# A change to a kernel

A Trainium2 kernel in Tile. Each change is traced through the code before it is run; then its result is given, and at the end why.

## The inputs

From the reference program:

~~~python
kernel_name = 'mk_adaln_ffn_d1_seqx_r2_d1fd78'
~~~

The reference program's inputs, by name, type and shape:

~~~text
x: float32 [8, 512, 1024]
cond_2048: float32 [8, 1024]
L0_cond_Wq: float32 [512, 512]
L0_cond_Wk: float32 [512, 512]
L0_cond_Wv: float32 [512, 512]
L0_cond_b: float32 [1]
L0_ffn_weight: int8 [1024, 1024]
L0_ffn_w_scale: float32 [1024, 1]
L0_ffn_bias: float32 [1024]
~~~

## The kernel

This version passes the check below.

~~~python
import math
from contextlib import ExitStack
import concourse.bass as bass
import concourse.tile as tile
from concourse import mybir
from concourse.masks import make_identity
from concourse._compat import with_exitstack
F32 = mybir.dt.float32
F16 = mybir.dt.float16
BF = mybir.dt.bfloat16
I8 = mybir.dt.int8
I32 = mybir.dt.int32
F32R = mybir.dt.float32r
AF = mybir.ActivationFunctionType
ALU = mybir.AluOpType
AX = mybir.AxisListType
PSUM = bass.MemoryType.PSUM
P = 128
DH = 32
HG = P // DH
HALF = 512
NEG = 1e30
HIGH = 3.0e38
ROUND = 12582912.0
EPS = 1e-7
@with_exitstack
def kernel_body(
    ctx: ExitStack,
    tc: tile.TileContext,
    x: bass.AP,
    cond: bass.AP,
    condT: bass.AP,
    wqT: bass.AP,
    wkT: bass.AP,
    wvT: bass.AP,
    att_b: bass.AP,
    w8T: bass.AP,
    w_scale: bass.AP,
    bias: bass.AP,
    out: bass.AP,
):
    nc = tc.nc
    B, C, T = x.shape
    N = out.shape[2]
    NG = C // P
    NT = T // P
    NH = T // HALF
    HN = HALF // P
    n_groups = B * NG
    n_halves = n_groups * NH
    n_steps = n_halves * NT
    SG = NH * NT
    UH = HG * HN
    NOT_SUMMED = 2
    SCALE = 1.0 / math.sqrt(DH)
    const = ctx.enter_context(tc.tile_pool(name="const", bufs=1))
    xpool = ctx.enter_context(tc.tile_pool(name="x", bufs=5))
    mpool = ctx.enter_context(tc.tile_pool(name="mask", bufs=2))
    qkpool = ctx.enter_context(tc.tile_pool(name="qk", bufs=2))
    stack = ctx.enter_context(tc.tile_pool(name="stack", bufs=4))
    epool = ctx.enter_context(tc.tile_pool(name="e", bufs=3))
    small = ctx.enter_context(tc.tile_pool(name="small", bufs=2))
    work = ctx.enter_context(tc.tile_pool(name="work", bufs=1))
    ps_s = ctx.enter_context(tc.tile_pool(name="ps_s", bufs=2, space=PSUM))
    ps_m = ctx.enter_context(tc.tile_pool(name="ps_m", bufs=1, space=PSUM))
    ps_av = ctx.enter_context(tc.tile_pool(name="ps_av", bufs=1, space=PSUM))
    ps_job = ctx.enter_context(tc.tile_pool(name="ps_job", bufs=1, space=PSUM))
    early = ["projections"]
    def bank(name, dtype=F32, shape=(P, HALF)):
        if early[0] == "projections":
            return ps_s.tile(list(shape), dtype, tag="s", name=name)
        return ps_job.tile(list(shape), dtype, tag="job", name=name)
    x_sb = {}
    def load_x(b, c):
        x_sb[b, c] = xpool.tile([P, T], F32, tag="x", name=f"x_{b}_{c}")
        nc.sync.dma_start(x_sb[b, c], x[b, c * P : (c + 1) * P, :])
    w_qk = {}
    def load_w(i, which):
        cols = slice(i % NG * P, (i % NG + 1) * P)
        name, src = (("wq", wqT), ("wk", wkT))[which]
        w = const.tile([P, NG, P], F32, tag=name, name=f"{name}_{i}")
        nc.sync.dma_start(w, src[:, cols].rearrange("(c p) o -> p c o", p=P))
        w_qk[i, which] = w
    wv_sb = const.tile([P, NG, C], F32, tag="wv", name="wv")
    load_w(0, 0)
    load_x(0, 0)
    load_x(0, 1)
    nb = const.tile([P, 1], F32, tag="nb", name="nb")
    nc.sync.dma_start(nb, att_b[0].partition_broadcast(P))
    cT = const.tile([P, B, NT], F32, tag="cT", name="cT")
    nc.sync.dma_start(cT, condT)
    nc.vector.tensor_scalar(nb, nb, NEG, None, ALU.add)
    ident = const.tile([P, P], BF, tag="ident", name="ident")
    make_identity(nc, ident)
    ones_b = const.tile([P, P], BF, tag="ones_b", name="ones_b")
    nc.gpsimd.memset(ones_b, 1.0)
    ones_f = const.tile([P, DH], F32, tag="ones_f", name="ones_f")
    nc.gpsimd.memset(ones_f, 1.0)
    rounding = const.tile([P, 2], F32, tag="rounding", name="rounding")
    nc.gpsimd.memset(rounding[:, 0:1], ROUND)
    nc.gpsimd.memset(rounding[:, 1:2], -ROUND)
    parts = []
    for a in range(2):
        part = const.tile([P, HN, HG, DH], BF, tag=f"part{a}", name=f"part{a}")
        nc.gpsimd.memset(part, 0.0)
        parts.append(part)
    w8_sb = const.tile([P, NT, N], BF, tag="w8", name="w8_sb")
    ws_sb = const.tile([P, N], F32, tag="ws", name="ws_sb")
    bias_sb = const.tile([P, N], F32, tag="bias", name="bias_sb")
    def load_ffn():
        nc.sync.dma_start(ws_sb, w_scale[0].partition_broadcast(P))
        nc.sync.dma_start(bias_sb, bias[0].partition_broadcast(P))
        for k in range(NT):
            w8 = work.tile([P, N // 4], I32, tag=("o", "o16")[k % 2], name=f"w8raw_{k}")
            nc.sync.dma_start(w8, w8T[k * P : (k + 1) * P, :])
            nc.gpsimd.tensor_copy(w8_sb[:, k, :], w8.bitcast(I8))
    masks = {}
    def load_mask(b):
        raw = work.tile([P, T], F32, tag="xr", name=f"mask_{b}")
        nc.sync.dma_start(raw, cond[b].partition_broadcast(P))
        masks[b] = raw
    def prepare_mask(b, step):
        if step == 0:
            raw = masks[b]
            top = mpool.tile([P, 1], F32, tag="top", name=f"top_{b}")
            nc.vector.tensor_reduce(top, raw, AX.X, ALU.max)
            less = mpool.tile([P, 1], F32, tag="less", name=f"less_{b}")
            nc.vector.tensor_scalar(less, top, -1.0, None, ALU.mult)
            kbias = mpool.tile([P, NT], F32, tag="kbias", name=f"kbias_{b}")
            nc.vector.tensor_scalar(kbias, cT[:, b, :], top, nb, ALU.subtract, ALU.mult)
            row = mpool.tile([P, T], BF, tag="row", name=f"row_{b}")
            masks[b] = row, top, kbias, raw, less
        elif step == 1:
            _, _, _, raw, less = masks[b]
            nc.scalar.activation(raw, raw, AF.Identity, bias=less)
        else:
            row, _, _, raw, _ = masks[b]
            nc.scalar.activation(row, raw, AF.Copy, scale=nb)
    full = {}
    splits = {}
    def project(i, which, h, part):
        b, g = divmod(i, NG)
        name = "qk"[which]
        w = w_qk[i, which]
        cols = slice(h * HALF, (h + 1) * HALF)
        if part == 0:
            jobs[name] = bank(f"{name}ps_{i}_{h}")
        acc = jobs[name]
        for c in range(part * NG // 2, (part + 1) * NG // 2):
            nc.tensor.matmul(acc, w[:, c, :], x_sb[b, c][:, cols], start=(c == 0), stop=(c == NG - 1))
        if part == 0:
            return
        if h == 0:
            high = work.tile([P, T], F32R, tag=f"{name}h", name=f"{name}h_{i}")
            low = work.tile([P, T], F32R, tag=f"{name}l", name=f"{name}l_{i}")
            splits[i, which] = high, low
        high, low = splits[i, which]
        f = qkpool.tile([P, HALF], F32, tag=f"{name}{h}", name=f"{name}f_{i}_{h}")
        full[i, which, h] = f
        top = masks[b][1]
        for dst in (high[:, cols], f):
            if which == 0:
                nc.scalar.activation(dst, acc, AF.Copy, scale=top)
            else:
                nc.scalar.copy(dst, acc)
        def rest():
            if which == 0:
                nc.vector.scalar_tensor_tensor(
                    low[:, cols], acc, top, high[:, cols].bitcast(F32), ALU.mult, ALU.subtract
                )
            else:
                nc.vector.tensor_tensor(
                    low[:, cols], acc, high[:, cols].bitcast(F32), ALU.subtract
                )
        later.append(rest)
    v_sb = {}
    def project_v(i, h, part):
        b, g = divmod(i, NG)
        HK = NT // 2
        if part == 0:
            jobs["v"] = bank(f"vps_{i}_{h}", shape=(P, HK, P))
        if h == 0 and part == 0:
            v_sb[i] = work.tile([P, NT, P], F32, tag="v", name=f"v_{i}", bufs=2)
        acc = jobs["v"]
        for t in range(part * HK // 2, (part + 1) * HK // 2):
            k = h * HK + t
            for c in range(NG):
                nc.tensor.matmul(
                    acc[:, t, :],
                    x_sb[b, c][:, k * P : (k + 1) * P],
                    wv_sb[:, c, g * P : (g + 1) * P],
                    start=(c == 0),
                    stop=(c == NG - 1),
                )
        if part == 1:
            nc.scalar.copy(v_sb[i][:, h * HK : (h + 1) * HK, :], acc)
    stacks = {}
    def stack_head(i, j, which):
        order = ((0, 0, 1, 1), (0, 1, 0, 1))[which]
        high_low = splits[i, which]
        s = stack.tile([P, T], F32R, tag="qk"[which], name=f"{'qk'[which]}s_{i}_{j}")
        for a, part in enumerate(order):
            nc.sync.dma_start(
                s[a * DH : (a + 1) * DH, :].bitcast(F32),
                high_low[part][j * DH : (j + 1) * DH, :].bitcast(F32),
            )
        stacks[i, j, which] = s
    tops = {}
    def maxima(k):
        X, u = divmod(k, UH)
        i, h = divmod(X, NH)
        j, n = divmod(u, HN)
        q, kk = stacks[i, j, 0], stacks[i, j, 1]
        row = masks[i // NG][0]
        if u == 0:
            tops[X] = small.tile([P, HN, HG], F32, tag="tops", name=f"tops_{X}")
        pool, tag = (ps_s, "s") if early[0] and k % 3 else (ps_m, "m")
        acc = pool.tile([P, NH, HALF], F32, tag=tag, name=f"mps_{k}")
        n0 = h * HN + n
        for a in range(NH):
            nc.tensor.matmul(
                acc[:, a, :],
                q[:, n0 * P : (n0 + 1) * P],
                kk[:, a * HALF : (a + 1) * HALF],
                start=True,
                stop=True,
            )
        rest = work.tile([P, T], BF, tag="rest", name=f"rest_{k}")
        nc.vector.tensor_tensor_reduce(
            out=rest,
            in0=acc.rearrange("p h t -> p (h t)"),
            in1=row,
            scale=-1.0,
            scalar=HIGH,
            op0=ALU.add,
            op1=ALU.min,
            accum_out=tops[X][:, n, j : j + 1],
        )
    shifts = {}
    def split_tops(X):
        left = tops.pop(X)
        part = parts[X % 2]
        for s in range(3):
            piece = part[:, :, :, s]
            nc.gpsimd.tensor_copy(piece, left)
            if s < 2:
                nc.gpsimd.tensor_tensor(left, left, piece, ALU.subtract)
    def place_tops(X):
        tr = bank(f"trps_{X}", BF, (P, HN, P))
        for n in range(HN):
            nc.tensor.transpose(tr[:, n, :], parts[X % 2][:, n].rearrange("p j r -> p (j r)"), ident)
        shifts[X] = small.tile([P, HN, P], BF, tag="shift", name=f"shift_{X}")
        nc.vector.tensor_copy(shifts[X], tr)
    exps = {}
    sums = {}
    def scores(s):
        X, kc = divmod(s, NT)
        i, h = divmod(X, NH)
        kbias = masks[i // NG][2]
        q = full[i, 0, h]
        kh, k0 = divmod(kc, HN)
        k = full[i, 1, kh]
        shift = shifts[X].rearrange("p n t -> p (n t)")
        accs = [ps_s.tile([P, 2, HALF], F32, tag="s", name=f"sps_{s}_{a}") for a in range(2)]
        for j in range(HG):
            r = slice(j * DH, (j + 1) * DH)
            nc.tensor.matmul(
                accs[j // 2][:, j % 2, :], ones_b[r, :], shift[r, :], start=True, stop=False
            )
        for j in range(HG):
            r = slice(j * DH, (j + 1) * DH)
            nc.tensor.matmul(
                accs[j // 2][:, j % 2, :],
                k[r, k0 * P : (k0 + 1) * P],
                q[r, :],
                start=False,
                stop=True,
            )
        e = epool.tile([P, HG, HALF], F32, tag="e", name=f"e_{s}")
        for a, acc in enumerate(accs):
            nc.scalar.activation(
                e[:, 2 * a : 2 * a + 2, :], acc, AF.Exp, bias=kbias[:, kc : kc + 1], scale=SCALE
            )
        exps[s] = e
    def add_up(s):
        X, kc = divmod(s, NT)
        if kc == 0 or s >= n_steps - NOT_SUMMED:
            return
        if kc == 1:
            sums[X] = work.tile([P, HG, HALF], F32, tag="sum", name=f"sum_{X}", bufs=2)
        other = exps[s - 1] if kc == 1 else sums[X]
        pieces = HG if s % SG in (10, 15) else 1
        for a in range(pieces):
            js = slice(a * HG // pieces, (a + 1) * HG // pieces)
            nc.gpsimd.tensor_tensor(sums[X][:, js, :], other[:, js, :], exps[s][:, js, :], ALU.add)
    accs_av = {}
    ys = {}
    def product(s):
        X, kc = divmod(s, NT)
        i, h = divmod(X, NH)
        if kc == 0:
            accs_av[X] = ps_av.tile([P, HALF], F32, tag="av", name=f"av_{X}")
        for j in range(HG):
            r = slice(j * DH, (j + 1) * DH)
            nc.tensor.matmul(
                accs_av[X][r, :],
                v_sb[i][:, kc, r],
                exps[s][:, j, :],
                start=(kc == 0),
                stop=(kc == NT - 1),
            )
        if kc == NT - 1:
            if h == 0:
                ys[i] = work.tile([P, T], F32, tag="y", name=f"y_{i}", bufs=2)
            nc.scalar.copy(ys[i][:, h * HALF : (h + 1) * HALF], accs_av.pop(X))
    dens = {}
    def denominators(X):
        acc = bank(f"dps_{X}")
        terms = [sums.pop(X)]
        if X == n_halves - 1:
            terms += [exps[s] for s in range(n_steps - NOT_SUMMED, n_steps)]
        for a, term in enumerate(terms):
            for j in range(HG):
                nc.tensor.matmul(
                    acc[j * DH : (j + 1) * DH, :],
                    ones_f,
                    term[:, j, :],
                    start=(a == 0),
                    stop=(a == len(terms) - 1),
                )
        dens[X] = work.tile([P, HALF], F32, tag="den", name=f"den_{X}")
        nc.vector.tensor_copy(dens[X], acc)
    def normalise(X, step):
        i, h = divmod(X, NH)
        d = dens[X]
        if step < HN:
            piece = d[:, step * P : (step + 1) * P]
            nc.vector.reciprocal(piece, piece)
        else:
            y = ys[i][:, h * HALF : (h + 1) * HALF]
            nc.vector.tensor_tensor(y, y, d, ALU.mult)
    quants = {}
    def quantise(i, step):
        y = ys[i]
        if step == 0:
            scale = small.tile([P, 1], F32, tag="scale", name=f"scale_{i}")
            nc.vector.tensor_reduce(scale, y, AX.X, ALU.max, apply_absolute_value=True)
            nc.vector.tensor_scalar(scale, scale, EPS, 1.0 / 127.0, ALU.max, ALU.mult)
            inv = small.tile([P, 1], F32, tag="inv", name=f"inv_{i}")
            nc.vector.reciprocal(inv, scale)
            quants[i] = inv, scale
        elif step == 1:
            nc.scalar.activation(y, y, AF.Identity, bias=rounding[:, 0:1], scale=quants[i][0])
        else:
            qt = work.tile([P, T], BF, tag="qt", name=f"qt_{i}")
            nc.scalar.activation(qt, y, AF.Identity, bias=rounding[:, 1:2])
            del ys[i]
            quants[i] = qt, quants[i][1]
    outs = {}
    def turn(i):
        qt, scale = quants.pop(i)
        tr = bank(f"qtps_{i}", BF, (P, NT, P))
        for k in range(NT):
            nc.tensor.transpose(tr[:, k, :], qt[:, k * P : (k + 1) * P], ident)
        qT = work.tile([P, NT, P], BF, tag="qT", name=f"qT_{i}")
        later.append(
            lambda: nc.vector.tensor_scalar(qT, tr, -128.0, 127.0, ALU.max, ALU.min)
        )
        outs[i] = qT, scale
    def linear(i, h):
        b, g = divmod(i, NG)
        if h == 0:
            xr = work.tile([P, T], F32, tag="xr", name=f"xr_{i}")
            nc.sync.dma_start(xr, x[b, g * P : (g + 1) * P, :])
            o = work.tile([P, N], F32, tag="o", name=f"o_{i}")
            o16 = work.tile([P, N], F16, tag="o16", name=f"o16_{i}")
            outs[i] += xr, o, o16
        qT, scale, xr, o, o16 = outs[i]
        cols = slice(h * HALF, (h + 1) * HALF)
        acc = bank(f"fps_{i}_{h}")
        for k in range(NT):
            nc.tensor.matmul(acc, qT[:, k, :], w8_sb[:, k, cols], start=(k == 0), stop=(k == NT - 1))
        def rest():
            nc.vector.scalar_tensor_tensor(
                o[:, cols], acc, scale, ws_sb[:, cols], ALU.mult, ALU.mult
            )
        def finish():
            nc.gpsimd.tensor_tensor(o16[:, cols], o[:, cols], bias_sb[:, cols], ALU.add)
            nc.gpsimd.tensor_tensor(o[:, cols], o16[:, cols], xr[:, cols], ALU.add)
            if h == NH - 1:
                nc.sync.dma_start(out[b, g * P : (g + 1) * P, :], o)
                del outs[i]
        later.append(rest)
        next_step.append(finish)
    ctx.enter_context(
        tc.manual_schedule(
            engines={
                mybir.EngineType.PE,
                mybir.EngineType.DVE,
                mybir.EngineType.Activation,
                mybir.EngineType.Pool,
            }
        )
    )
    jobs = {}
    later = []
    next_step = []
    def flush(items):
        while items:
            items.pop(0)()
    LEAD = 1
    Q0 = 13 - 2 * SG
    def group(i):
        return 0 <= i < n_groups
    def half(X):
        return 0 <= X < n_halves
    def before_units(i, slot):
        if slot == 6 and group(i - 1):
            denominators(2 * i - 1)
        if slot == 12 and group(i):
            denominators(2 * i)
        if slot in (7, 15):
            X = 2 * i + (1 if slot == 7 else 2)
            if half(X):
                place_tops(X)
    def between_units(i, slot):
        if slot in (13, 14) and group(i + 2):
            project(i + 2, 0, 0, slot - 13)
        if slot in (0, 1) and group(i + 1):
            project(i + 1, 0, 1, slot)
        if 2 <= slot < 6 and group(i + 1):
            h, part = divmod(slot - 2, 2)
            project(i + 1, 1, h, part)
        if 8 <= slot < 12 and group(i + 1):
            h, part = divmod(slot - 8, 2)
            project_v(i + 1, h, part)
        if slot == 15 and group(i - 1):
            turn(i - 1)
        if slot in (6, 12) and group(i - 2):
            linear(i - 2, slot // 12)
    def after_units(i, slot):
        if 6 <= slot <= 10 and group(i - 1):
            normalise(2 * i - 1, slot - 6)
        if slot >= 12 and group(i):
            normalise(2 * i, slot - 12)
        if slot == 0 and group(i - 1):
            normalise(2 * i - 2, 4)
        if 11 <= slot <= 13 and group(i - 1):
            quantise(i - 1, slot - 11)
        if group(i + 1):
            b, g = divmod(i + 1, NG)
            if slot in (1, 2, 4, 6):
                stack_head(i + 1, (slot + 1) // 2 if slot > 1 else 0, 0)
            if slot in (5, 6):
                stack_head(i + 1, slot - 5, 1)
                if slot == 6:
                    stack_head(i + 1, 2, 1)
                    stack_head(i + 1, 3, 1)
            if slot in (2, 6) and group(i + 2):
                load_w(i + 2, slot // 6)
            if g == NG - 2 and slot == 13 and b + 1 < B:
                load_mask(b + 1)
            if g == NG - 1 and b + 1 < B:
                if slot < 3:
                    prepare_mask(b + 1, slot)
                if slot == 7:
                    load_x(b + 1, 0)
                if slot == 11:
                    for c in range(1, NG):
                        load_x(b + 1, c)
    load_mask(0)
    load_x(0, 2)
    load_x(0, 3)
    load_w(0, 1)
    for step in range(3):
        prepare_mask(0, step)
    for s in range(Q0, n_steps):
        i, slot = divmod(s, SG)
        if s == -NT - LEAD:
            early[0] = "maxima"
        if s == 0:
            early[0] = None
        if s >= 0:
            scores(s)
        k = 2 * (s + NT + LEAD)
        units = 0 <= k < n_halves * UH
        late = s % NT == NT - 1
        if late and units:
            maxima(k)
        if s >= 1:
            product(s - 1)
        if late and half((s + 1) // NT):
            split_tops((s + 1) // NT)
        flush(next_step)
        if late and s >= 1:
            add_up(s - 1)
        if s >= 0 and s % NT != NT - 2:
            add_up(s)
        before_units(i, slot)
        if units and not late:
            maxima(k)
        between_units(i, slot)
        if units:
            maxima(k + 1)
        flush(later)
        after_units(i, slot)
        if s == 8 - SG:
            load_ffn()
        if s == 3 - SG:
            nc.sync.dma_start(wv_sb, wvT.rearrange("(c p) o -> p c o", p=P))
    last = n_groups - 1
    product(n_steps - 1)
    normalise(2 * last, 4)
    denominators(2 * last + 1)
    for step in range(5):
        normalise(2 * last + 1, step)
    linear(last - 1, 0)
    quantise(last, 0)
    flush(later)
    linear(last - 1, 1)
    for step in range(1, 3):
        quantise(last, step)
    flush(later)
    flush(next_step)
    turn(last)
    flush(later)
    for h in range(NH):
        linear(last, h)
        flush(later)
        flush(next_step)
def kernel(
    x,
    cond_2048,
    L0_cond_Wq,
    L0_cond_Wk,
    L0_cond_Wv,
    L0_cond_b,
    L0_ffn_weight,
    L0_ffn_w_scale,
    L0_ffn_bias,
):
    import numpy as np
    import concourse.bacc as bacc
    from concourse.bass_utils import run_bass_kernel_spmd as run
    x = np.asarray(x)
    cond = np.asarray(cond_2048)
    B, C, T = x.shape
    n_out = np.asarray(L0_ffn_weight).shape[0]
    ins = {
        "x": x,
        "cond": cond,
        "condT": cond.reshape(B, T // P, P).transpose(2, 0, 1),
        "wqT": np.asarray(L0_cond_Wq).T,
        "wkT": np.asarray(L0_cond_Wk).T,
        "wvT": np.asarray(L0_cond_Wv).T,
        "att_b": np.asarray(L0_cond_b).reshape(1, 1),
        "w8T": np.ascontiguousarray(np.asarray(L0_ffn_weight).T).view(np.int32),
        "w_scale": np.asarray(L0_ffn_w_scale).reshape(1, n_out),
        "bias": np.asarray(L0_ffn_bias).reshape(1, n_out),
    }
    nc = bacc.Bacc("TRN2", target_bir_lowering=False, num_devices=1)
    arrays, args = {}, []
    for name, a in ins.items():
        a = np.ascontiguousarray(a)
        arrays[f"in_{name}"] = a
        args.append(
            nc.dram_tensor(
                f"in_{name}", a.shape, mybir.dt.from_np(a.dtype), kind="ExternalInput"
            ).ap()
        )
    args.append(nc.dram_tensor("out_0", (B, C, n_out), F32, kind="ExternalOutput").ap())
    with tile.TileContext(nc) as tc:
        kernel_body(tc, *args)
    r = run(nc, [arrays], core_ids=[0])
    return r.results[0]["out_0"]
~~~

## The check

Each version is built for the chip and then run in the instruction-level simulator with its race detector on. The run must end, and the outputs must be finite and agree with the reference within bounds. A version can fail by a data race, a semaphore race, a deadlock, NaN or inf, wrong values, a read of memory that it has not written, or a refusal by the build. The simulator fills memory that was never written with NaN and refuses most reads of bytes that still belong to an earlier tile. Tile gives a tile its slot at its first write; tiles of one tag take their slots in the order in which the code first writes them, while other ready work may be reordered; a deadlock over slots is found when the kernel is built. The race detector takes semaphore waits and drains, with what follows from them, as order. Queue order serves between TensorE's matmuls and transposes, except in the row-tile case below; on another engine it does not order a compute instruction's write after an earlier compute instruction's read, whatever the distance. It also counts as data races, when nothing orders them, two engines on one PSUM bank and 32-partition quadrant, reads included; two matmuls from different row tiles of one tiling mode into one bank and quadrant; and two Pool instructions in which different Q7 cores both read or both write the same 16 partitions, the cores being counted from each operand's start partition. A wait on an engine's compute instruction covers its earlier compute instructions. Most reads of SBUF or PSUM bytes last written under another tensor's name are refused, padding included.

## Change 1, to the kernel above

~~~diff
--- before.py
+++ after.py
@@ -51,7 +51,7 @@
     n_steps = n_halves * NT
     SG = NH * NT
     UH = HG * HN
-    NOT_SUMMED = 2
+    last = n_groups - 1
     SCALE = 1.0 / math.sqrt(DH)
     const = ctx.enter_context(tc.tile_pool(name="const", bufs=1))
     xpool = ctx.enter_context(tc.tile_pool(name="x", bufs=5))
@@ -65,10 +65,8 @@
     ps_m = ctx.enter_context(tc.tile_pool(name="ps_m", bufs=1, space=PSUM))
     ps_av = ctx.enter_context(tc.tile_pool(name="ps_av", bufs=1, space=PSUM))
     ps_job = ctx.enter_context(tc.tile_pool(name="ps_job", bufs=1, space=PSUM))
-    early = ["projections"]
+    early = [True]
     def bank(name, dtype=F32, shape=(P, HALF)):
-        if early[0] == "projections":
-            return ps_s.tile(list(shape), dtype, tag="s", name=name)
         return ps_job.tile(list(shape), dtype, tag="job", name=name)
     x_sb = {}
     def load_x(b, c):
@@ -82,9 +80,12 @@
         nc.sync.dma_start(w, src[:, cols].rearrange("(c p) o -> p c o", p=P))
         w_qk[i, which] = w
     wv_sb = const.tile([P, NG, C], F32, tag="wv", name="wv")
-    load_w(0, 0)
+    load_w(0, 1)
     load_x(0, 0)
     load_x(0, 1)
+    load_w(0, 0)
+    load_x(0, 2)
+    load_x(0, 3)
     nb = const.tile([P, 1], F32, tag="nb", name="nb")
     nc.sync.dma_start(nb, att_b[0].partition_broadcast(P))
     cT = const.tile([P, B, NT], F32, tag="cT", name="cT")
@@ -127,15 +128,16 @@
             less = mpool.tile([P, 1], F32, tag="less", name=f"less_{b}")
             nc.vector.tensor_scalar(less, top, -1.0, None, ALU.mult)
             kbias = mpool.tile([P, NT], F32, tag="kbias", name=f"kbias_{b}")
-            nc.vector.tensor_scalar(kbias, cT[:, b, :], top, nb, ALU.subtract, ALU.mult)
             row = mpool.tile([P, T], BF, tag="row", name=f"row_{b}")
             masks[b] = row, top, kbias, raw, less
         elif step == 1:
-            _, _, _, raw, less = masks[b]
+            _, _, kbias, raw, less = masks[b]
             nc.scalar.activation(raw, raw, AF.Identity, bias=less)
+            nc.scalar.activation(kbias, cT[:, b, :], AF.Identity, bias=less)
         else:
-            row, _, _, raw, _ = masks[b]
+            row, _, kbias, raw, _ = masks[b]
             nc.scalar.activation(row, raw, AF.Copy, scale=nb)
+            nc.scalar.activation(kbias, kbias, AF.Copy, scale=nb)
     full = {}
     splits = {}
     def project(i, which, h, part):
@@ -173,6 +175,41 @@
                     low[:, cols], acc, high[:, cols].bitcast(F32), ALU.subtract
                 )
         later.append(rest)
+    def first_projections():
+        pair = ps_s.tile([P, NH, HALF], F32, tag="s", name="kps_0")
+        accs = [(1, 0, pair[:, 0, :]), (1, 1, pair[:, 1, :]), (0, 0, bank("qps_0"))]
+        for c in range(NG):
+            for which, h, acc in accs:
+                nc.tensor.matmul(
+                    acc,
+                    w_qk[0, which][:, c, :],
+                    x_sb[0, c][:, h * HALF : (h + 1) * HALF],
+                    start=(c == 0),
+                    stop=(c == NG - 1),
+                )
+        top = masks[0][1]
+        for which in (1, 0):
+            name = "qk"[which]
+            high = work.tile([P, T], F32R, tag=f"{name}h", name=f"{name}h_0")
+            low = work.tile([P, T], F32R, tag=f"{name}l", name=f"{name}l_0")
+            splits[0, which] = high, low
+        for which, h, acc in accs:
+            name = "qk"[which]
+            f = qkpool.tile([P, HALF], F32, tag=f"{name}{h}", name=f"{name}f_0_{h}")
+            full[0, which, h] = f
+            if which == 0:
+                nc.scalar.activation(f, acc, AF.Copy, scale=top)
+            elif h == 0:
+                nc.vector.tensor_copy(f, acc)
+            else:
+                nc.scalar.copy(f, acc)
+        for which, h, acc in accs:
+            cols = slice(h * HALF, (h + 1) * HALF)
+            high, low = splits[0, which]
+            nc.scalar.copy(high[:, cols], full[0, which, h])
+            nc.gpsimd.tensor_tensor(
+                low[:, cols], full[0, which, h], high[:, cols].bitcast(F32), ALU.subtract
+            )
     v_sb = {}
     def project_v(i, h, part):
         b, g = divmod(i, NG)
@@ -206,16 +243,17 @@
             )
         stacks[i, j, which] = s
     tops = {}
+    def maxima_bank(k):
+        pool, tag = (ps_s, "s") if early[0] and k % 3 else (ps_m, "m")
+        return pool.tile([P, NH, HALF], F32, tag=tag, name=f"mps_{k}")
     def maxima(k):
         X, u = divmod(k, UH)
         i, h = divmod(X, NH)
         j, n = divmod(u, HN)
         q, kk = stacks[i, j, 0], stacks[i, j, 1]
-        row = masks[i // NG][0]
         if u == 0:
             tops[X] = small.tile([P, HN, HG], F32, tag="tops", name=f"tops_{X}")
-        pool, tag = (ps_s, "s") if early[0] and k % 3 else (ps_m, "m")
-        acc = pool.tile([P, NH, HALF], F32, tag=tag, name=f"mps_{k}")
+        acc = maxima_bank(k)
         n0 = h * HN + n
         for a in range(NH):
             nc.tensor.matmul(
@@ -225,6 +263,26 @@
                 start=True,
                 stop=True,
             )
+        take_maxima(k, acc, X, j, n)
+    def first_maxima(k):
+        if k == 0:
+            tops[0] = small.tile([P, HN, HG], F32, tag="tops", name="tops_0")
+        n = k // 2
+        accs = [maxima_bank(k + j) for j in range(2)]
+        for a in range(NH):
+            for j in range(2):
+                r = slice(j * DH, (j + 1) * DH)
+                nc.tensor.matmul(
+                    accs[j][:, a, :],
+                    full[0, 0, 0][r, n * P : (n + 1) * P],
+                    full[0, 1, a][r, :],
+                    start=True,
+                    stop=True,
+                )
+        for j in range(2):
+            take_maxima(k + j, accs[j], 0, j, n)
+    def take_maxima(k, acc, X, j, n):
+        row = masks[X // NH // NG][0]
         rest = work.tile([P, T], BF, tag="rest", name=f"rest_{k}")
         nc.vector.tensor_tensor_reduce(
             out=rest,
@@ -284,15 +342,12 @@
         exps[s] = e
     def add_up(s):
         X, kc = divmod(s, NT)
-        if kc == 0 or s >= n_steps - NOT_SUMMED:
+        if kc == 0 or X == n_halves - 1:
             return
         if kc == 1:
             sums[X] = work.tile([P, HG, HALF], F32, tag="sum", name=f"sum_{X}", bufs=2)
         other = exps[s - 1] if kc == 1 else sums[X]
-        pieces = HG if s % SG in (10, 15) else 1
-        for a in range(pieces):
-            js = slice(a * HG // pieces, (a + 1) * HG // pieces)
-            nc.gpsimd.tensor_tensor(sums[X][:, js, :], other[:, js, :], exps[s][:, js, :], ALU.add)
+        nc.gpsimd.tensor_tensor(sums[X], other, exps[s], ALU.add)
     accs_av = {}
     ys = {}
     def product(s):
@@ -314,22 +369,26 @@
                 ys[i] = work.tile([P, T], F32, tag="y", name=f"y_{i}", bufs=2)
             nc.scalar.copy(ys[i][:, h * HALF : (h + 1) * HALF], accs_av.pop(X))
     dens = {}
+    def add_rows(acc, term, start, stop):
+        for j in range(HG):
+            nc.tensor.matmul(
+                acc[j * DH : (j + 1) * DH, :], ones_f, term[:, j, :], start=start, stop=stop
+            )
+    def take_denominators(X, acc):
+        dens[X] = work.tile([P, HALF], F32, tag="den", name=f"den_{X}")
+        nc.vector.tensor_copy(dens[X], acc)
     def denominators(X):
         acc = bank(f"dps_{X}")
-        terms = [sums.pop(X)]
-        if X == n_halves - 1:
-            terms += [exps[s] for s in range(n_steps - NOT_SUMMED, n_steps)]
-        for a, term in enumerate(terms):
-            for j in range(HG):
-                nc.tensor.matmul(
-                    acc[j * DH : (j + 1) * DH, :],
-                    ones_f,
-                    term[:, j, :],
-                    start=(a == 0),
-                    stop=(a == len(terms) - 1),
-                )
-        dens[X] = work.tile([P, HALF], F32, tag="den", name=f"den_{X}")
-        nc.vector.tensor_copy(dens[X], acc)
+        add_rows(acc, sums.pop(X), True, True)
+        take_denominators(X, acc)
+    last_sum = []
+    def last_denominators(s):
+        kc = s % NT
+        if kc == 0:
+            last_sum.append(ps_m.tile([P, HALF], F32, tag="m", name="dps_last"))
+        add_rows(last_sum[0], exps[s], kc == 0, kc == NT - 1)
+        if kc == NT - 1:
+            take_denominators(n_halves - 1, last_sum[0])
     def normalise(X, step):
         i, h = divmod(X, NH)
         d = dens[X]
@@ -340,41 +399,50 @@
             y = ys[i][:, h * HALF : (h + 1) * HALF]
             nc.vector.tensor_tensor(y, y, d, ALU.mult)
     quants = {}
+    def largest(i, h=None):
+        y = ys[i] if h is None else ys[i][:, h * HALF : (h + 1) * HALF]
+        top = small.tile([P, 1], F32, tag=f"top{h or 0}", name=f"ytop_{i}_{h or 0}")
+        nc.vector.tensor_reduce(top, y, AX.X, ALU.max, apply_absolute_value=True)
+        return top
+    def find_scale(i, top):
+        scale = small.tile([P, 1], F32, tag="scale", name=f"scale_{i}")
+        nc.vector.tensor_scalar(scale, top, EPS, 1.0 / 127.0, ALU.max, ALU.mult)
+        inv = small.tile([P, 1], F32, tag="inv", name=f"inv_{i}")
+        nc.vector.reciprocal(inv, scale)
+        qt = work.tile([P, T], BF, tag="qt", name=f"qt_{i}")
+        quants[i] = inv, scale, qt
+    def round_y(i, step, cols=slice(0, T)):
+        inv, _, qt = quants[i]
+        y = ys[i][:, cols]
+        if step == 0:
+            nc.scalar.activation(y, y, AF.Identity, bias=rounding[:, 0:1], scale=inv)
+        else:
+            nc.scalar.activation(qt[:, cols], y, AF.Identity, bias=rounding[:, 1:2])
     def quantise(i, step):
-        y = ys[i]
         if step == 0:
-            scale = small.tile([P, 1], F32, tag="scale", name=f"scale_{i}")
-            nc.vector.tensor_reduce(scale, y, AX.X, ALU.max, apply_absolute_value=True)
-            nc.vector.tensor_scalar(scale, scale, EPS, 1.0 / 127.0, ALU.max, ALU.mult)
-            inv = small.tile([P, 1], F32, tag="inv", name=f"inv_{i}")
-            nc.vector.reciprocal(inv, scale)
-            quants[i] = inv, scale
-        elif step == 1:
-            nc.scalar.activation(y, y, AF.Identity, bias=rounding[:, 0:1], scale=quants[i][0])
+            find_scale(i, largest(i))
         else:
-            qt = work.tile([P, T], BF, tag="qt", name=f"qt_{i}")
-            nc.scalar.activation(qt, y, AF.Identity, bias=rounding[:, 1:2])
-            del ys[i]
-            quants[i] = qt, quants[i][1]
+            round_y(i, step - 1)
     outs = {}
-    def turn(i):
-        qt, scale = quants.pop(i)
+    def turn(i, pieces=1):
+        _, scale, qt = quants.pop(i)
         tr = bank(f"qtps_{i}", BF, (P, NT, P))
-        for k in range(NT):
-            nc.tensor.transpose(tr[:, k, :], qt[:, k * P : (k + 1) * P], ident)
         qT = work.tile([P, NT, P], BF, tag="qT", name=f"qT_{i}")
-        later.append(
-            lambda: nc.vector.tensor_scalar(qT, tr, -128.0, 127.0, ALU.max, ALU.min)
-        )
-        outs[i] = qT, scale
+        def rest(ks):
+            nc.vector.tensor_scalar(qT[:, ks, :], tr[:, ks, :], -128.0, 127.0, ALU.max, ALU.min)
+        for a in range(pieces):
+            ks = slice(a * NT // pieces, (a + 1) * NT // pieces)
+            for k in range(ks.start, ks.stop):
+                nc.tensor.transpose(tr[:, k, :], qt[:, k * P : (k + 1) * P], ident)
+            later.append(lambda ks=ks: rest(ks))
+        xr = work.tile([P, T], F32, tag="xr", name=f"xr_{i}")
+        b, g = divmod(i, NG)
+        nc.sync.dma_start(xr, x[b, g * P : (g + 1) * P, :])
+        o = work.tile([P, N], F32, tag="o", name=f"o_{i}")
+        o16 = work.tile([P, N], F16, tag="o16", name=f"o16_{i}")
+        outs[i] = qT, scale, xr, o, o16
     def linear(i, h):
         b, g = divmod(i, NG)
-        if h == 0:
-            xr = work.tile([P, T], F32, tag="xr", name=f"xr_{i}")
-            nc.sync.dma_start(xr, x[b, g * P : (g + 1) * P, :])
-            o = work.tile([P, N], F32, tag="o", name=f"o_{i}")
-            o16 = work.tile([P, N], F16, tag="o16", name=f"o16_{i}")
-            outs[i] += xr, o, o16
         qT, scale, xr, o, o16 = outs[i]
         cols = slice(h * HALF, (h + 1) * HALF)
         acc = bank(f"fps_{i}_{h}")
@@ -385,13 +453,15 @@
                 o[:, cols], acc, scale, ws_sb[:, cols], ALU.mult, ALU.mult
             )
         def finish():
-            nc.gpsimd.tensor_tensor(o16[:, cols], o[:, cols], bias_sb[:, cols], ALU.add)
-            nc.gpsimd.tensor_tensor(o[:, cols], o16[:, cols], xr[:, cols], ALU.add)
-            if h == NH - 1:
+            engine = nc.vector if i == last else nc.gpsimd
+            engine.tensor_tensor(o16[:, cols], o[:, cols], bias_sb[:, cols], ALU.add)
+            engine.tensor_tensor(o[:, cols], o16[:, cols], xr[:, cols], ALU.add)
+            if i == last:
+                nc.sync.dma_start(out[b, g * P : (g + 1) * P, cols], o[:, cols])
+            elif h == NH - 1:
                 nc.sync.dma_start(out[b, g * P : (g + 1) * P, :], o)
-                del outs[i]
         later.append(rest)
-        next_step.append(finish)
+        finishes.append(finish)
     ctx.enter_context(
         tc.manual_schedule(
             engines={
@@ -404,20 +474,21 @@
     )
     jobs = {}
     later = []
-    next_step = []
+    finishes = []
     def flush(items):
         while items:
             items.pop(0)()
     LEAD = 1
-    Q0 = 13 - 2 * SG
+    FIRST = -NT - LEAD
+    FIRST_ROWS = 4
     def group(i):
         return 0 <= i < n_groups
     def half(X):
         return 0 <= X < n_halves
     def before_units(i, slot):
-        if slot == 6 and group(i - 1):
+        if slot == 3 and group(i - 1):
             denominators(2 * i - 1)
-        if slot == 12 and group(i):
+        if slot == 11 and group(i):
             denominators(2 * i)
         if slot in (7, 15):
             X = 2 * i + (1 if slot == 7 else 2)
@@ -431,24 +502,45 @@
         if 2 <= slot < 6 and group(i + 1):
             h, part = divmod(slot - 2, 2)
             project(i + 1, 1, h, part)
-        if 8 <= slot < 12 and group(i + 1):
+        if i < 0:
+            if slot in (7, 8):
+                project(0, 0, 1, slot - 7)
+            if 9 <= slot < 13:
+                h, part = divmod(slot - 9, 2)
+                project_v(0, h, part)
+        elif 8 <= slot < 12 and group(i + 1):
             h, part = divmod(slot - 8, 2)
             project_v(i + 1, h, part)
-        if slot == 15 and group(i - 1):
-            turn(i - 1)
-        if slot in (6, 12) and group(i - 2):
-            linear(i - 2, slot // 12)
+        slots = (2, 4) if i == last else (6, 12)
+        if slot in slots and group(i - 2):
+            linear(i - 2, slots.index(slot))
+        if i == last:
+            if slot == 12:
+                turn(i - 1)
+            if slot in (13, 14):
+                linear(i - 1, slot - 13)
     def after_units(i, slot):
-        if 6 <= slot <= 10 and group(i - 1):
-            normalise(2 * i - 1, slot - 6)
-        if slot >= 12 and group(i):
-            normalise(2 * i, slot - 12)
-        if slot == 0 and group(i - 1):
-            normalise(2 * i - 2, 4)
-        if 11 <= slot <= 13 and group(i - 1):
-            quantise(i - 1, slot - 11)
-        if group(i + 1):
-            b, g = divmod(i + 1, NG)
+        if slot in (3, 4, 5, 7) and group(i - 1):
+            normalise(2 * i - 1, (3, 4, 5, 7).index(slot))
+        if slot == 8 and group(i - 1):
+            normalise(2 * i - 1, 4)
+        if slot in (11, 12, 13) and group(i):
+            normalise(2 * i, slot - 11)
+        if i == last:
+            if slot in (14, 15):
+                normalise(2 * i, slot - 11)
+        else:
+            if slot == 15 and group(i):
+                normalise(2 * i, 3)
+            if slot == 0 and group(i - 1):
+                normalise(2 * i - 2, 4)
+        if 9 <= slot <= 11 and group(i - 1):
+            quantise(i - 1, slot - 9)
+        if i < 0 and slot == 8:
+            for j in (2, 3, 0, 1):
+                stack_head(0, j, 1)
+                stack_head(0, j, 0)
+        if group(i + 1) and i >= 0:
             if slot in (1, 2, 4, 6):
                 stack_head(i + 1, (slot + 1) // 2 if slot > 1 else 0, 0)
             if slot in (5, 6):
@@ -456,8 +548,10 @@
                 if slot == 6:
                     stack_head(i + 1, 2, 1)
                     stack_head(i + 1, 3, 1)
-            if slot in (2, 6) and group(i + 2):
-                load_w(i + 2, slot // 6)
+        if group(i + 1):
+            b, g = divmod(i + 1, NG)
+            if group(i + 2) and (slot in (2, 6) if i >= 0 else slot in (7, 8)):
+                load_w(i + 2, slot // 6 if i >= 0 else slot - 7)
             if g == NG - 2 and slot == 13 and b + 1 < B:
                 load_mask(b + 1)
             if g == NG - 1 and b + 1 < B:
@@ -469,65 +563,66 @@
                     for c in range(1, NG):
                         load_x(b + 1, c)
     load_mask(0)
-    load_x(0, 2)
-    load_x(0, 3)
-    load_w(0, 1)
+    nc.sync.dma_start(wv_sb, wvT.rearrange("(c p) o -> p c o", p=P))
     for step in range(3):
         prepare_mask(0, step)
-    for s in range(Q0, n_steps):
+    first_projections()
+    for s in range(FIRST, n_steps):
         i, slot = divmod(s, SG)
-        if s == -NT - LEAD:
-            early[0] = "maxima"
         if s == 0:
-            early[0] = None
+            early[0] = False
         if s >= 0:
             scores(s)
-        k = 2 * (s + NT + LEAD)
-        units = 0 <= k < n_halves * UH
-        late = s % NT == NT - 1
+        k = 2 * (s - FIRST)
+        units = k < n_halves * UH
+        rows = s < FIRST + FIRST_ROWS
+        late = s % NT == NT - 1 and s >= -1
         if late and units:
             maxima(k)
         if s >= 1:
             product(s - 1)
+            if s > n_steps - NT:
+                last_denominators(s - 1)
         if late and half((s + 1) // NT):
             split_tops((s + 1) // NT)
-        flush(next_step)
+        if slot in (10, 13) or i == last:
+            flush(finishes)
         if late and s >= 1:
             add_up(s - 1)
         if s >= 0 and s % NT != NT - 2:
             add_up(s)
         before_units(i, slot)
-        if units and not late:
+        if rows:
+            first_maxima(k)
+        elif units and not late:
             maxima(k)
         between_units(i, slot)
-        if units:
+        if units and not rows:
             maxima(k + 1)
+        if slot == 15 and group(i - 1) and i < last:
+            turn(i - 1)
         flush(later)
         after_units(i, slot)
-        if s == 8 - SG:
+        if s == FIRST + 3:
             load_ffn()
-        if s == 3 - SG:
-            nc.sync.dma_start(wv_sb, wvT.rearrange("(c p) o -> p c o", p=P))
-    last = n_groups - 1
     product(n_steps - 1)
-    normalise(2 * last, 4)
-    denominators(2 * last + 1)
+    last_denominators(n_steps - 1)
+    tops_y = [largest(last, 0)]
+    flush(finishes)
     for step in range(5):
         normalise(2 * last + 1, step)
-    linear(last - 1, 0)
-    quantise(last, 0)
-    flush(later)
-    linear(last - 1, 1)
-    for step in range(1, 3):
-        quantise(last, step)
-    flush(later)
-    flush(next_step)
-    turn(last)
+    tops_y.append(largest(last, 1))
+    nc.vector.tensor_tensor(tops_y[0], tops_y[0], tops_y[1], ALU.max)
+    find_scale(last, tops_y[0])
+    for h in range(NH):
+        for step in range(2):
+            round_y(last, step, slice(h * HALF, (h + 1) * HALF))
+    turn(last, NH)
     flush(later)
     for h in range(NH):
         linear(last, h)
         flush(later)
-        flush(next_step)
+        flush(finishes)
 def kernel(
     x,
     cond_2048,
~~~

### Trace

1. The diff, hunk by hunk:
- `last` moves up and `NOT_SUMMED` goes.
- `bank()` now always uses `ps_job`, tag "job", bufs=1. `early` becomes a boolean.
- The load order of weights and x changes.
- `kbias` is built on ScalarE from `less` and `nb`.
- `first_projections` is new: a ps_s pair plus one "job" bank. It writes `full[0,...]`, `splits[0,...]`, and the qh/ql/kh/kl tags.
- `maxima` is split, and `first_maxima` uses 32-row matmuls into ps_m and ps_s.
- `add_up` loses its pieces and skips the last half.
- `denominators` is split, and `last_denominators` uses ps_m.
- `quantise` is split. `turn` now makes xr, o and o16.
- `finish` runs on VectorE for the last group, and `finishes` is flushed at slots 10 and 13.
- `denominators` moves from slots 6 and 12 to slots 3 and 11.
- The other projections of group 0 move to slots 7–12 of i=-1. The last group gets its own slots.
- `normalise`, `quantise`, `stack_head` and `load_w` move.
- The main loop starts at `FIRST`, and the tail is rewritten.

2. Sizes: the mask of the first batch loads x pieces 0..3, so NG=4. HALF=512 with the two-half code gives T=1024, NT=8, NH=2, HN=4, SG=16, UH=16. `FIRST = -NT - LEAD` is -9, so the first trip has i=-1, slot=7. PSUM holds ps_s 2×2 banks, ps_m 2, ps_av 1 and ps_job 1, which is 8 in all. The Trainium skill's PSUM page gives 8 banks per partition, so it fits with nothing spare.

3. `kbias`: it was (cT − top)·nb. It is now Identity(cT + less), with less = −top, then Copy scaled by nb. The values are the same, and step 2 reads what step 1 wrote. `cT` is loaded before the first `prepare_mask`. Equivalent.

4. `first_projections`: per c it writes pair[:,0], pair[:,1] and the job bank, three distinct banks, each with one `start=(c == 0)`. Could one start clear another's bits? By the PSUM page the zero region is one 2 KiB bank, and each accumulator fills its own. ScalarE and VectorE both read `pair`: `nc.vector.tensor_copy(f, acc)` reads bank 0 and `nc.scalar.copy(f, acc)` reads bank 1. GpSimd reads only `full` and `high`, both in SBUF. No conflict.

5. `first_maxima`: k=0,2,4,6 at s=-9..-6. The tiles are (ps_m, ps_s), (ps_s, ps_m), (ps_s, ps_s), (ps_m, ps_s). Row tiles 0 and 32 run side by side, so could they meet in one bank? Each j has its own `accs[j]`, and two live tiles never share a bank. A reused slot waits for the VectorE read in `take_maxima`. Units j=0,1 by n=0..3 are exactly u=0..7, and s=-5 continues at k=8 with j=2. Closed by `accs = [maxima_bank(k + j) for j in range(2)]`.

6. `load_w(1, 0)` is issued at slot 7 of i=-1, yet `project(0, 0, 1, 1)` at slot 8 still reads `w_qk[0, 0]`, and tag "wq" has one slot. Does the DMA overwrite early, or block? The old tile is released only after all its accessors, so the DMA waits for the slot 8 matmuls. Those need x pieces and the q bank, none of which lies behind that DMA; SP is not among the manual engines. The result is a delay only.

7. `stack_head` for group 0 comes at slot 8, after `flush(later)` has written `low` for q half 1. `first_projections` wrote the other columns. All of `high` and `low` is written before the copy.

8. Now the single "job" slot, by trip. In steady state for 0 ≤ i with group(i+1):
- slots 0, 1: q projection parts 0, 1;
- slots 2, 3 and 4, 5: k projection, `h, part = divmod(slot - 2, 2)`;
- slots 8, 9 and 10, 11: v projection, `h, part = divmod(slot - 8, 2)`;
- slots 13, 14: q projection of i+2.
Each pair takes the bank once, `if part == 0: jobs[...] = bank(...)`, and part 1 keeps writing the same tile before its ScalarE copy.

9. Does anything take the bank between part 0 and part 1? Within a step the order is `before_units(i, slot)`, then maxima, then `between_units(i, slot)`. `place_tops` at slots 7 and 15 and `linear` at 6 and 12 fall outside every pair. `denominators` now runs at slots 3 and 11, inside `before_units`.

10. Run s=10 and 11 with i=0 (group(1) holds, since NG=4). At s=10, `between_units` calls `project_v(1, 1, 0)`: `vps_1_1` takes the only "job" slot, and matmuls for t=0,1 are issued. At s=11, `before_units` hits `if slot == 11 and group(i): denominators(2 * i)`. It calls `acc = bank(f"dps_{X}")` and then `add_rows`, whose first matmul is the first write of `dps_0`. Only afterwards does `between_units` issue `project_v(1, 1, 1)`, the second half of `vps_1_1`, and its `nc.scalar.copy`.

11. Can `dps_0` get the slot? `vps_1_1` is released after all of its accessors, and these include the part 1 matmuls and the copy. The part 1 matmuls are behind the `dps_0` matmuls on TensorE, and `tc.manual_schedule` names `mybir.EngineType.PE`, so that queue stays in code order. `dps_0` waits for the release of `vps_1_1`, the release waits for part 1, and part 1 waits behind `dps_0`. That is a cycle.

12. Is there an escape? `ps_job` is opened with `bufs=1`, and the new `bank` has no other branch. Before the change, denominators at 6 and 12 stood after the pairs 2–5 and 8–11, with no such overlap. Slot 3 repeats the fault from i=1: `kps_2_0` is opened at slot 2, then `denominators(1)` comes before part 1 at slot 3.

13. Remaining places. `last_denominators` takes ps_m from s−1 = n_steps−8, while the maxima end at k = n_halves·16, reached at s = n_steps − 9, so that bank is free. Tag "xr": mask 1 is written at slot 13 of i=1 and used by slot 2 of i=2. xr_0, traced at slot 15, waits for it and is first read at slot 10. In the tail, `ys` is complete before `largest`. Tag "top0" lies in `small`, apart from the mask's "top" in `mpool`. Nothing here fails earlier.

14. Weighing: the cycle over the one "job" slot is met on every schedule that keeps TensorE in code order, and a deadlock over slots is found while building, before any value is computed. It should be the first failure. The only doubt is whether the manual schedule truly pins TensorE's order. The forecast is a deadlock around `vps_1_1` and `dps_0`.

Verdict before the run: it deadlocks (chance of passing: 8 in 100).

### Result

The version deadlocked.

~~~text
DeadlockException: Deadlock detected!
Tile xr_0_1654 (needed by I-1655, InstDMACopy from kernel.py::440) is waiting for a slot of tag 'xr' of pool 'work' (bufs=1); all of that tag's slots are held by mask_1_1565.
Tile x_1_1_2178 (needed by I-2179, InstDMACopy from kernel.py::74) is waiting for a slot of tag 'x' of pool 'x' (bufs=5); all of that tag's slots are held by x_0_0_94, x_0_1_96, x_0_2_100, x_0_3_102, x_1_0_2004.
Tile wq_3_1119 (needed by I-1120, InstDMACopy from kernel.py::80) is waiting for a slot of tag 'wq' of pool 'const' (bufs=1); all of that tag's slots are held by wq_2_507.
Tile wk_3_1289 (needed by I-1290, InstDMACopy from kernel.py::80) is waiting for a slot of tag 'wk' of pool 'const' (bufs=1); all of that tag's slots are held by wk_2_667.
Tile dps_0_844 (needed by I-845, InstMatmult from kernel.py::374) is waiting for a slot of tag 'job' of pool 'ps_job' (bufs=1); all of that tag's slots are held by vps_1_1_812.
If the tiles on a line above must be live at the same time, raise bufs= for their tag or give some of them another tag.
  line 667, in kernel: with tile.TileContext(nc) as tc:
~~~

## Trying a fix

Steps 10 to 12 found this. The message's `dps_0_844`, waiting for the 'job' slot (bufs=1) held by `vps_1_1_812`, is their cycle at slot 11. Slot 3 carries the same slip, so both calls must move to the boundaries between pairs, slots 2 and 10.

~~~diff
--- before.py
+++ after.py
@@ -487,7 +487,7 @@
         return 0 <= X < n_halves
     def before_units(i, slot):
-        if slot == 3 and group(i - 1):
+        if slot == 2 and group(i - 1):
             denominators(2 * i - 1)
-        if slot == 11 and group(i):
+        if slot == 10 and group(i):
             denominators(2 * i)
         if slot in (7, 15):
~~~

In `before_units` at slots 2 and 10 the previous pair has ended and its deferred reads are flushed, while the next pair opens later in the step. The sums are complete after slots 15 and 7. The single "den" slot is free after `normalise` at slots 0 and 8. The other waiting tiles in the message should follow the stalled queues. The remaining risk is a fault in the many rewritten parts that the build stop hid. Chance of passing: 83 in 100.

The patched version gave wrong values.

~~~text
output 0 (8, 512, 1024): relative error 4.809e+00 (under 2e-2 is asked for); farthest at (7, 305, 665): -537.0833129882812 for -6.227834701538086
~~~

### A second try, on top of the first

The run ends now, so the first cause held; this fault lay behind it. The farthest value, -537.08 for -6.23, is at (7, 305, 665). With B=8 and NG=4, n_groups is 32 and `last` is 31. Batch 7, channel 305 belongs to g=2, hence group 30, `last - 1`. Its first half, X=60, gets reciprocal step 3 at slot 15 of i=30. The multiply, step 4, is due at slot 0 of i=31, but change 1 put that call under the `else:` of `if i == last:`, so i=31 skips it. No other line calls `normalise(60, 4)`, so `quantise(30, ...)` takes half of y undivided, its scale likely far too large. The slot 0 call must run for every i. Only step 3 belongs to the branch, since the last group does it at slot 14.

~~~diff
--- before.py
+++ after.py
@@ -530,9 +530,8 @@
             if slot in (14, 15):
                 normalise(2 * i, slot - 11)
-        else:
-            if slot == 15 and group(i):
-                normalise(2 * i, 3)
-            if slot == 0 and group(i - 1):
-                normalise(2 * i - 2, 4)
+        elif slot == 15 and group(i):
+            normalise(2 * i, 3)
+        if slot == 0 and group(i - 1):
+            normalise(2 * i - 2, 4)
         if 9 <= slot <= 11 and group(i - 1):
             quantise(i - 1, slot - 9)
~~~

Group 30 now gets its multiply at slot 0 of i=31, after all four reciprocals and before `quantise` at slot 9. The "den" tile of X=60 is free before X=61 takes the slot at slot 2. Earlier groups keep their order, and group 31 does its steps 3 and 4 at slots 14 and 15. No tile is added. A second wrong value, hidden under this large error, remains possible, but the other halves each count five steps. Chance of passing: 92 in 100.

The patched version passed the check.

The run confirms both patches together; neither was run on a chip. They cure the faults and keep the change's plan, but leave `denominators` one slot less after its sums. The first cause's "must move" is too strong: by the code, a call between `flush(later)` and `after_units(i, slot)` at slots 3 and 11 breaks the cycle too. So do slots 6 and 12, but only with the `normalise` calls moved behind them, since those read `dens[X]` from slots 3 and 11 on. Neither was run. The first forecast counts on a `normalise` call at slot 0, which was missing at i=31; the "den" slot was free there all the same, since the last use of `dens[60]` was then the reciprocal at slot 15 of i=30.

## Why change 1 failed

Two rules decide the case. A tile in a one-slot tag is released only after its last accessor, so on a queue kept in code order a second tile of that tag may not be first written between two parts of the first. The refusal and the code show it. Before the change, slots 6 and 12 kept `denominators` outside the pairs.

The second rule concerns values. Where the `else` of a branch on `i == last` holds a call that serves group `i - 1`, it is the group before the last that loses the work, not the last. `normalise(2 * i - 2, 4)` is such a call. Before the change it stood under `if slot == 0 and group(i - 1):` alone and ran for every such i. The build and the race detector have nothing to object to in a missing multiply; the comparison with the reference finds it.

On a chip. The build stops while the instructions are being ordered, so no program exists and nothing reaches a chip.

The trace in hindsight. Steps 10 to 12 decided the first failure, and step 14 rightly expected it to come first.

The trace missed the second fault. Step 1 says only that `normalise` moves, and no step counts its calls per half. Such a count for the last two groups shows four of five steps for X=60.

Step 2 is false in "the mask of the first batch loads x pieces 0..3": the pieces come from `load_x(0, 0)` to `load_x(0, 3)`. NG=4 stands.

These numbers hold on recount: 8 PSUM banks, FIRST = -9, units 0 to 7, and k = n_halves·16 reached at s = n_steps − 9.

The result settles step 14's doubt about TensorE order. It also supports step 6, since `wq_2` holds the slot that `wq_1` must have left. Step 12's second overlap, `kps_2_0` at slot 3, was not run alone; the patched version removes it with slot 2. Step 13's reading of `xr` fits the passing run but was not tested alone.

To carry over. When a one-slot tag serves jobs that stay open across two steps, list open and close per slot in code order, including calls made earlier within the closing step, whenever another user of that tag is moved. When a schedule gets a branch for the last group, count each half's steps on both sides of it, since a call in the branch may serve the group before.
